# A change to a kernel

A Trainium2 kernel in Tile for eight cores. Each change is traced through the code before it is run; then its result is given, and at the end why.

## The inputs

From the reference program:

~~~python
kernel_name = 'mk_adj_resnorm_d4_adj_r2_e2d566'
~~~

The reference program's inputs, by name, type and shape, before any split over the cores:

~~~text
x: bfloat16 [4096, 128]
adj: bfloat16 [4096, 4096]
L0_gnn_W_in: bfloat16 [128, 128]
L0_gnn_W_out: bfloat16 [128, 128]
L1_gnn_t: bfloat16 [1]
L1_gnn_alpha: bfloat16 [1]
L1_gnn_W: bfloat16 [128, 128]
L1_gnn_b: bfloat16 [128]
L2_gnn_W0: bfloat16 [3, 128, 128]
L2_gnn_b0: bfloat16 [128]
L2_gnn_W1: bfloat16 [3, 128, 128]
L2_gnn_b1: bfloat16 [128]
L3_gnn_beta1: bfloat16 [1]
L3_gnn_beta2: bfloat16 [1]
~~~

## The kernel

This version passes the check below.

~~~python
import heapq
from concourse import mybir
import concourse.bass as bass
from concourse.masks import make_identity
F32 = mybir.dt.float32
BF = mybir.dt.bfloat16
OP = mybir.AluOpType
ACT = mybir.ActivationFunctionType
AX = mybir.AxisListType
NC = 8
N = 4096
R = N // NC
H = 128
NT = R // 128
EPS = 1e-5
SHIFT = 20.0
BETA_MAX = 18.0
PIECE = 0.53
LAND = {2: 1.8, 3: 2.6}
def input_shard_spec():
    return {"adj": (("core_a", "core_b", "hbm"), None)}
def kernel(tc, ins, outs):
    nc = tc.nc
    with tc.sbuf_pool(name="persist", bufs=1) as sb, tc.sbuf_pool(name="work", bufs=4) as wk, \
            tc.psum_pool(name="psum", bufs=1) as ps:
        _body(tc, nc, ins, outs, sb, wk, ps)
class Line:
    def __init__(self):
        self.now, self.n, self.heap, self.free = 0.0, 0, [], {}
    def push(self, gen, at, rank=1, want=None, n=None):
        if n is None:
            self.n += 1
            n = self.n
        heapq.heappush(self.heap, (at, rank, n, gen, want))
    def add(self, gen, after=0.0):
        self.push(gen, self.now + after)
    def run(self):
        while self.heap:
            self.now, rank, n, gen, want = heapq.heappop(self.heap)
            if want:
                free = self.free.get(want[0], 0.0)
                if free > self.now + 1e-6:
                    self.push(gen, free, rank, want, n)
                    continue
                self.free[want[0]] = self.now + want[1]
            try:
                step = next(gen)
            except StopIteration:
                continue
            if isinstance(step, tuple):
                self.push(gen, self.now, step[2], step[:2])
            else:
                self.push(gen, self.now + step)
def on(engine, hop):
    def run(us, issue, wait=True, rank=0):
        yield (engine, us, rank)
        issue()
        if wait:
            yield us + hop
    return run
V, S, T, G = on("V", 0.14), on("S", 0.16), on("T", 0.17), on("G", 0.22)
def _body(tc, nc, ins, outs, sb, wk, ps):
    ps2 = tc.psum_pool(name="psum_small", bufs=1)
    psq = ps2.__enter__()
    adj, x = ins["adj"], ins["x"]
    ve, ac, pe, gp = nc.vector, nc.scalar, nc.tensor, nc.gpsimd
    def acc(name, dt=F32, w=512):
        return ps.tile([128, w], dt, name=name, tag="acc", bufs=4)
    def pq_(name, dt=F32, w=512):
        return psq.tile([128, w], dt, name=name, tag="pq", bufs=3)
    def tp_(name, dt=BF, w=512):
        return psq.tile([128, w], dt, name=name, tag="tp", bufs=1)
    A2 = [sb.tile([128, 2, NT, R], BF, name=f"A{q}") for q in range(NT)]
    A = [A2[c // 2][:, c % 2] for c in range(NC)]
    AT = sb.tile([128, NT, NC, R], BF, name="AT")
    X0 = sb.tile([128, NC, NT, H], BF, name="X0")
    xo = sb.tile([128, NT, H], BF, name="xo")
    ident = sb.tile([128, 128], BF, name="ident")
    make_identity(nc, ident[:])
    for c in range(NC):
        if c == 1:
            pid = nc.sync.partition_id()
            nc.sync.dma_start(out=xo[:], in_=x[bass.ds(pid * R, R), :].rearrange("(p t) f -> p t f", t=NT))
        if c == 0:
            for u in range(0, NT, 2):
                nc.sync.dma_start(out=A[0][:, u:u + 2, :],
                                  in_=adj[:, 0:R].rearrange("(p t) j -> p t j", t=NT)[:, u:u + 2, :])
            continue
        if c == NC - 2:
            nc.sync.dma_start(out=X0[:], in_=x.rearrange("(c p t) f -> p c t f", c=NC, t=NT))
        nc.sync.dma_start(out=A[c],
                          in_=adj[:, c * R:(c + 1) * R].rearrange("(p t) j -> p t j", t=NT))
    def wload(name, ap):
        w = sb.tile([128, H], BF, name=name)
        nc.sync.dma_start(out=w[:], in_=ap)
        return w
    Win = wload("Win", ins["L0_gnn_W_in"][:, :])
    Wout = wload("Wout", ins["L0_gnn_W_out"][:, :])
    W1n = wload("W1n", ins["L1_gnn_W"][:, :])
    sc = sb.tile([128, 3], BF, name="sc")
    for i, nm in enumerate(["L1_gnn_alpha", "L3_gnn_beta1", "L3_gnn_beta2"]):
        nc.sync.dma_start(out=sc[:, i:i + 1], in_=ins[nm][:].unsqueeze(0).to_broadcast([128, 1]))
    b1bc = wload("b1bc", ins["L1_gnn_b"][:].unsqueeze(0).to_broadcast([128, H]))
    Wc = [[wload(f"Wc{l}{k}", ins[f"L2_gnn_W{l}"][k, :, :]) for k in range(3)] for l in range(2)]
    cb = []
    for l in range(2):
        t = sb.tile([128, H], BF, name=f"cb{l}")
        gp.memset(t[:], 0.0)
        nc.sync.dma_start(out=t[0:1, :], in_=ins[f"L2_gnn_b{l}"][:].unsqueeze(0))
        cb.append(t)
    ones = sb.tile([128, 128], BF, name="ones")
    gp.memset(ones[:], 1.0)
    mhalf = sb.tile([128, 2], F32, name="mhalf")
    gp.memset(mhalf[:], -0.5)
    def gbuf(name):
        return [sb.tile([128, NC, 258], BF, name=f"{name}{q}") for q in range(NT)]
    ga, gb_, gc = (gbuf(n) for n in ("ga", "gb", "gc"))
    G1, G2, GT, GH, GT2 = ([g[:, :, 0:H] for g in l] for l in (ga, gb_, gc, ga, gb_))
    GA = [[g[:] for g in l] for l in (gc, ga)]
    FO = [g[:, :, 0:2 * H].rearrange("p c (t f) -> p c t f", t=2) for g in gb_[:2]]
    PA = sb.tile([128, NC, R + 8], BF, name="PA")
    RA = sb.tile([128, NC, R + 8], BF, name="RA")
    nsem = 1 + 4 * 8
    with tc.collective(replica_groups=[list(range(NC))],
                       shared_outs=[g[:] for g in ga + gb_ + gc + [RA]], sems=nsem) as cc:
        semi = iter(cc.sems)
        link = [cc, semi]
        line = Line()
        arrive = {}
        def send(dst, src, key=None):
            if key is not None:
                arrive[key] = line.now + LAND[len(key[0])]
            cc, semi = link
            s = next(semi)
            inc = cc.remote_dma_broadcast_einops(dst, src, remote_sem=s, repeat="R p f -> S p R f")
            cc.wait_inc(s, inc, acquire=[dst])
        rs = sb.tile([128, NT, NC], F32, name="rs")
        with tc.manual_schedule(engines={mybir.EngineType.PE, mybir.EngineType.DVE, mybir.EngineType.Activation}):
            warm = acc("warm")
            for _ in range(16):
                pe.matmul(warm[:, 0:128], lhsT=ident[:], rhs=ident[:], start=True, stop=True)
            yps = {}
            def l0_mm(it, c):
                if it not in yps:
                    yps[it] = acc(f"yp{it}")
                for q in range(NT):
                    pe.matmul(yps[it][:, 0:128], lhsT=X0[:, c, q, :], rhs=AT[:, q, c, it * 128:(it + 1) * 128],
                              start=(q, c) == (0, 0), stop=(q, c) == (NT - 1, NC - 1))
            for c in range(NC):
                if c == NC - 1:
                    for k in range(NC - 1):
                        l0_mm(0, k)
                pts = [(tp_ if t == 3 else pq_)(f"pt{c}_{t}", BF) for t in range(NT)]
                if c == 0:
                    for t in range(NT):
                        for it in range(2):
                            pe.transpose(pts[t][:, it * 128:(it + 1) * 128], A[c][:, it, t:R:NT], ident[:])
                for t in range(NT):
                    pt = pts[t]
                    for it in range(2 if c == 0 else 0, NT):
                        pe.transpose(pt[:, it * 128:(it + 1) * 128], A[c][:, it, t:R:NT], ident[:])
                    csl = PA[:, c, R + 2 * t:R + 2 * t + 2].bitcast(F32)
                    if t % 2:
                        ac.activation(AT[:, t, c, :], pt[:], ACT.Copy, accum_out=csl)
                    else:
                        ve.tensor_scalar(AT[:, t, c, :], pt[:], 1.0, None, op0=OP.mult, op1=OP.add, accum_out=csl)
                pp = acc(f"pp{c}")
                for it in range(NT):
                    pe.matmul(pp[:], lhsT=xo[:, it, :], rhs=A[c][:, it, :], start=it == 0, stop=it == NT - 1)
                ac.activation(PA[:, c, 0:R], pp[:], ACT.Copy)
                for t in range(NT):
                    junk = wk.tile([128, R], BF, name="junk", bufs=2)
                    ve.tensor_scalar(junk[:], A[c][:, t, :], 1.0, None, op0=OP.mult, op1=OP.add,
                                     accum_out=rs[:, t, c:c + 1])
        s = next(semi)
        inc = cc.remote_dma_broadcast_einops(RA[:], PA[:], remote_sem=s, rearrange="R p S f -> S p R f")
        cc.wait_inc(s, inc, acquire=[RA[:]])
        scf = sb.tile([128, 3], F32, name="scf")
        ve.tensor_copy(out=scf[:], in_=sc[:])
        alpha = scf[:, 0:1]
        om_alpha = sb.tile([128, 1], F32, name="om_alpha")
        ve.tensor_scalar(om_alpha[:], alpha, -1.0, 1.0, op0=OP.mult, op1=OP.add)
        deg = sb.tile([128, NT], F32, name="deg")
        ve.tensor_reduce(deg[:], rs[:], axis=AX.X, op=OP.add)
        def guarded_recip(dst, d, cmp, tag):
            z = wk.tile([128, NT], F32, name=f"z{tag}")
            ve.tensor_scalar(z[:], d, 0.0, None, op0=cmp)
            u = wk.tile([128, NT], F32, name=f"u{tag}")
            if cmp == OP.is_le:
                ve.scalar_tensor_tensor(u[:], d, 0.0, z[:], op0=OP.max, op1=OP.add)
            else:
                ve.tensor_tensor(u[:], d, z[:], op=OP.add)
            ve.reciprocal(dst, u[:])
            return z
        rrow = sb.tile([128, NT], F32, name="rrow")
        guarded_recip(rrow[:], deg[:], OP.is_le, "r")
        inv1 = sb.tile([128, NT], F32, name="inv1")
        od = sb.tile([128, NT], F32, name="od")
        ve.tensor_scalar(od[:], deg[:], alpha, om_alpha[:], op0=OP.mult, op1=OP.add)
        z1 = guarded_recip(inv1[:], od[:], OP.is_equal, "o")
        ve.tensor_scalar(z1[:], z1[:], -1.0, 1.0, op0=OP.mult, op1=OP.add)
        ve.tensor_tensor(inv1[:], inv1[:], z1[:], op=OP.mult)
        cdeg = sb.tile([128, NT], F32, name="cdeg")
        ve.tensor_reduce(cdeg[:], RA[:, :, R:R + 8].bitcast(F32).rearrange("p r t -> p t r"), axis=AX.X, op=OP.add)
        rcol = sb.tile([128, NT], F32, name="rcol")
        guarded_recip(rcol[:], cdeg[:], OP.is_le, "c")
        def ln_stats(v, mv):
            st = wk.tile([128, 6], F32, name="st")
            yield from V(0.2, lambda: ve.bn_stats(st[:], v))
            yield from V(0.08, lambda: ve.bn_aggr(mv, st[:]))
        def layernorm(v, dst):
            mv = wk.tile([128, 2], F32, name="mv")
            yield from ln_stats(v, mv[:])
            va = wk.tile([128, 1], F32, name="va")
            yield from V(0.07, lambda: ve.tensor_scalar(va[:], mv[:, 1:2], EPS, None, op0=OP.add))
            rstd = wk.tile([128, 1], F32, name="rstd")
            yield from G(0.51, lambda: gp.tensor_tensor(rstd[:], va[:], mhalf[:, 0:1], op=OP.pow))
            yield from V(0.26, lambda: ve.tensor_scalar(dst, v, mv[:, 0:1], rstd[:], op0=OP.subtract, op1=OP.mult))
        def transposed(dst, src, scale=None):
            p = tp_("tp", BF, 128)[:, 0:128]
            yield from T(0.07, lambda: pe.transpose(p, src, ident[:]))
            kw = {} if scale is None else {"scale": scale}
            yield from S(0.2, lambda: ac.activation(dst, p, ACT.Copy, **kw))
        X1 = sb.tile([128, NT, H], BF, name="X1")
        X1T = sb.tile([128, NT, 128], BF, name="X1T")
        W1T = sb.tile([128, H], BF, name="W1T")
        def l0_main():
            line.add(transposed(W1T[:], W1n[:]))
            for it in range(NT):
                for c in range(NC - 1 if it == 0 else 0, NC):
                    yield from T(PIECE / 2, lambda: l0_mm(it, c), False, 1)
                line.add(l0_tail(it, yps[it]), PIECE / 2 + 0.17)
            yield from main()
        def l0_tail(it, yp):
            yT = wk.tile([128, 128], BF, name="yT")
            yield from S(0.25, lambda: ac.activation(yT[:], yp[:, 0:128], ACT.Copy))
            p1 = pq_("p1")
            yield from T(0.07, lambda: pe.matmul(p1[:, 0:128], lhsT=yT[:], rhs=Win[:], start=True, stop=True))
            v = wk.tile([128, H], F32, name="v0")
            yield from V(0.26, lambda: ve.scalar_tensor_tensor(v[:], p1[:, 0:128], rrow[:, it:it + 1], xo[:, it, :],
                                                               op0=OP.mult, op1=OP.add), False)
            while line.now < 4.0:
                yield 0.1
            p2 = pq_("p2")
            def out_side():
                for r in range(NC):
                    pe.matmul(p2[:, 0:128], lhsT=RA[:, r, it:R:NT], rhs=Wout[:], start=r == 0, stop=r == NC - 1)
            yield from T(0.55, out_side)
            v2 = wk.tile([128, H], F32, name="v2")
            yield from V(0.26, lambda: ve.scalar_tensor_tensor(v2[:], p2[:, 0:128], rcol[:, it:it + 1], v[:],
                                                               op0=OP.mult, op1=OP.add))
            yield from layernorm(v2[:], X1[:, it, :])
            send(G1[it], X1[:, it, :], ("G1", it))
            yield from transposed(X1T[:, it, :], X1[:, it, :], om_alpha[:])
        def prod(G, key, tag, feat_major, emit, pre=None):
            p = [acc(f"{tag}{it}") for it in range(NT)]
            todo = {it: list(range(NT)) for it in range(NT)}
            pq = {}
            while todo:
                pick = [(it, q) for it in todo for q in todo[it] if line.now >= arrive.get((key, q), 1e9)]
                if not pick:
                    yield 0.05
                    continue
                it, q = pick[0]
                first, last = len(todo[it]) == NT, len(todo[it]) == 1
                todo[it].remove(q)
                if last and pre:
                    pq[it] = pq_("pq")[:, 0:128]
                    yield from T(0.14, lambda: pre(it, pq[it]), False, 1)
                def some(cs):
                    for c in cs:
                        a = AT[:, q, c, it * 128:(it + 1) * 128]
                        g = G[q][:, c, :]
                        pe.matmul(p[it][:, 0:128], lhsT=g if feat_major else a, rhs=a if feat_major else g,
                                  start=first and c == 0, stop=last and c == NC - 1)
                for c in range(0, NC, 4):
                    yield from T(PIECE / 2, lambda: some(range(c, c + 4)), False, 1)
                if last:
                    del todo[it]
                    line.add(emit(it, p[it], pq.get(it)), PIECE / 2 + 0.17)
                else:
                    yield PIECE / 2 - 0.1
        X2 = sb.tile([128, NT, H], BF, name="X2")
        X2T = sb.tile([128, NT, 128], BF, name="X2T")
        def pre1(it, pq):
            pe.matmul(pq, lhsT=X1T[:, it, :], rhs=W1T[:], start=True, stop=False)
        def emit1(it, p, pq):
            y = wk.tile([128, 128], BF, name="y1")
            yield from S(0.25, lambda: ac.activation(y[:], p[:, 0:128], ACT.Copy, scale=alpha))
            yield from T(0.07, lambda: pe.matmul(pq, lhsT=y[:], rhs=W1T[:], start=False, stop=True))
            v = wk.tile([128, H], F32, name="v0")
            yield from V(0.26, lambda: ve.scalar_tensor_tensor(v[:], pq, inv1[:, it:it + 1], b1bc[:],
                                                               op0=OP.mult, op1=OP.add))
            v2 = wk.tile([128, H], F32, name="v2")
            yield from V(0.2, lambda: ve.scalar_tensor_tensor(v2[:], v[:], 0.0, X1[:, it, :], op0=OP.max, op1=OP.add))
            yield from layernorm(v2[:], X2[:, it, :])
            send(G2[it], X2[:, it, :], ("G2", it))
            yield from transposed(X2T[:, it, :], X2[:, it, :])
        Hh = sb.tile([128, NT, H], BF, name="Hh")
        HhT = sb.tile([128, NT, 128], BF, name="HhT")
        def cheb(l, Gin, kin, Gt, kt, xT, tail):
            T1 = sb.tile([128, NT, H], BF, name=f"T1_{l}")
            T1T = sb.tile([128, NT, 128], BF, name=f"T1T_{l}")
            def emit_a(it, p, _):
                yield from V(0.26, lambda: ve.tensor_copy(out=T1[:, it, :], in_=p[:, 0:128]))
                send(Gt[it], T1[:, it, :], (kt, it))
                yield from transposed(T1T[:, it, :], T1[:, it, :])
            def pre_b(it, pq):
                pe.matmul(pq, lhsT=ones[:], rhs=cb[l][:], start=True, stop=False)
                pe.matmul(pq, lhsT=xT[:, it, :], rhs=Wc[l][0][:], start=False, stop=False)
                pe.matmul(pq, lhsT=T1T[:, it, :], rhs=Wc[l][1][:], start=False, stop=False)
            def emit_b(it, p, pq):
                t2 = wk.tile([128, 128], BF, name="t2")
                yield from V(0.26, lambda: ve.scalar_tensor_tensor(t2[:], p[:, 0:128], 2.0, xT[:, it, :],
                                                                   op0=OP.mult, op1=OP.subtract))
                yield from T(0.07, lambda: pe.matmul(pq, lhsT=t2[:], rhs=Wc[l][2][:], start=False, stop=True))
                line.add(elu_exp(pq, e := wk.tile([128, H], F32, name="ee")))
                yield from tail(it, pq, e, p)
            def elu_exp(pq, e):
                m = wk.tile([128, H], F32, name="em")
                yield from S(0.25, lambda: ac.activation(m[:], pq, ACT.Relu, scale=-1.0))
                yield from S(0.2, lambda: ac.activation(e[:], m[:], ACT.Exp, scale=-1.0), False)
            yield from prod(Gin, kin, f"ca{l}_", False, emit_a)
            yield from prod(Gt, kt, f"cb{l}_", True, emit_b, pre_b)
        def tail_h(it, pq, e, p):
            r = wk.tile([128, H], F32, name="er")
            yield from V(0.26, lambda: ve.tensor_scalar(r[:], pq, 0.0, -1.0, op0=OP.max, op1=OP.add))
            yield 0.22
            yield from V(0.25, lambda: ve.tensor_tensor(Hh[:, it, :], e[:], r[:], op=OP.add))
            send(GH[it], Hh[:, it, :], ("GH", it))
            yield from transposed(HhT[:, it, :], Hh[:, it, :])
        XN = [sb.tile([128, NT, 258], BF, name=f"XN{l}") for l in range(2)]
        XB = [sb.tile([128, NT, 128], BF, name=f"XB{l}") for l in range(2)]
        epsrow = sb.tile([128, 2], F32, name="epsrow")
        gp.memset(epsrow[:, 0:1], 0.0)
        gp.memset(epsrow[:, 1:2], EPS)
        bh = sb.tile([128, 1], F32, name="bh")
        ve.tensor_scalar(bh[:], scf[:, 1:2], float(H) ** -0.5, None, op0=OP.mult)
        for l in range(2):
            gp.memset(XN[l][:, :, 256:258], 1.0)
        mine = {}
        def attn_send(l, it, xn, bank):
            p = bank[:, 256:320].bitcast(BF)
            yield from T(0.07, lambda: pe.transpose(p, xn, ident[:]))
            if l == 0:
                yield from S(0.2, lambda: ac.activation(XN[l][:, it, 0:128], p, ACT.Copy, scale=float(H) ** -0.5), False)
            else:
                yield from V(0.2, lambda: ve.tensor_copy(out=XN[l][:, it, 0:128], in_=p))
            if l == 0:
                yield from S(0.2, lambda: ac.activation(XB[l][:, it, :], p, ACT.Copy, scale=bh[:]), False)
            else:
                yield from V(0.17, lambda: ve.tensor_scalar(XB[l][:, it, :], XN[l][:, it, 0:128], scf[:, 2:3], None,
                                                            op0=OP.mult), False)
            send(GA[l][it], XN[l][:, it, :], (f"GA{l}", it))
            mine[l, it] = line.now + 0.3
        def tail_x3(it, pq, e, p):
            r = wk.tile([128, H], F32, name="er")
            yield from V(0.26, lambda: ve.scalar_tensor_tensor(r[:], pq, 0.0, X2[:, it, :], op0=OP.max, op1=OP.add))
            v = wk.tile([128, H], F32, name="v2")
            yield 0.22
            yield from V(0.2, lambda: ve.tensor_tensor(v[:], r[:], e[:], op=OP.add))
            mv = wk.tile([128, 2], F32, name="mv")
            yield from ln_stats(v[:], mv[:])
            ab = wk.tile([128, 2], F32, name="ab")
            yield from V(0.07, lambda: ve.scalar_tensor_tensor(ab[:], mv[:, 1:2].to_broadcast([128, 2]),
                                                               1e-24 * EPS / H, epsrow[:], op0=OP.max, op1=OP.add))
            rs2 = wk.tile([128, 2], F32, name="rs2")
            yield from G(0.51, lambda: gp.tensor_tensor(rs2[:, 0:1], ab[:, 0:1], mhalf[:, 0:1], op=OP.pow))
            line.add(x3_norm(it, v, mv, ab, rs2))
            xn = wk.tile([128, H], BF, name="xn")
            yield from V(0.26, lambda: ve.tensor_scalar(xn[:], v[:], mv[:, 0:1], rs2[:, 0:1], op0=OP.subtract,
                                                        op1=OP.mult))
            yield from attn_send(0, it, xn[:], p)
        def x3_norm(it, v, mv, ab, rs2):
            yield from G(0.51, lambda: gp.tensor_tensor(rs2[:, 1:2], ab[:, 1:2], mhalf[:, 0:1], op=OP.pow))
            yield from V(0.26, lambda: ve.tensor_scalar(XN[0][:, it, 128:256], v[:], mv[:, 0:1], rs2[:, 1:2],
                                                        op0=OP.subtract, op1=OP.mult), False)
        def masks():
            for g in range(NC):
                q, c = g // 2, 4 * (g % 2)
                for u in range(0, 4, 2):
                    yield from V(0.35, lambda: ve.tensor_scalar(
                        A[g][:, u:u + 2, :], AT[:, q, c + u:c + u + 2, :], 0.0, 1e-30, op0=OP.is_gt, op1=OP.max),
                        False, 2)
                    yield 1.1
        def main():
            yield from prod(G1, "G1", "a1_", True, emit1, pre1)
            line.add(masks(), 2.0)
            yield from cheb(0, G2, "G2", GT, "T1", X2T, tail_h)
            yield from cheb(1, GH, "GH", GT2, "T2", HhT, tail_x3)
            yield from attn((tail_a, tail_b))
        X4 = sb.tile([128, NT, H], BF, name="X4")
        scores = {}
        def score_bank():
            if not scores:
                ps2.__exit__(None, None, None)
                scores["ctx"] = tc.psum_pool(name="psum_scores", bufs=1, reuse_waits="tile")
                scores["pool"] = scores["ctx"].__enter__()
            return scores["pool"]
        def attn(tails):
            po, Ps, done = {}, {}, {}
            todo = [(l, it, q) for l in range(2) for it in range(NT) for q in range(NT)]
            total, groups = len(todo), []
            count = {}
            def score(l, it, q):
                s_ = score_bank().tile([128, NC, 128], F32, name="s", tag="s", bufs=2)
                for c in range(NC):
                    pe.matmul(s_[:, c, :], lhsT=GA[l][q][:, c, 0:128], rhs=XB[l][:, it, :], start=True, stop=True)
                return s_
            def soft(n, s_):
                l, it, q = groups[n]
                e = wk.tile([128, NC, 128], BF, name="e", bufs=3)
                P = wk.tile([128, NC, 128], BF, name="P", bufs=4)
                parts = 2 if n >= total - 2 else 1
                for u in range(parts):
                    k = slice(NC // parts * u, NC // parts * (u + 1))
                    yield from S(0.905 if parts == 1 else 0.48, lambda: ac.activation(
                        e[:, k, :], s_[:, k, :], ACT.Exp, bias=-SHIFT), False, 1)
                    if u == parts - 1:
                        done[n] = line.now + 0.95 / parts
                    yield 1.05 if parts == 1 else 0.63
                    b = slice(u, u + 1) if parts == 2 else slice(0, 2)
                    four = [t[:].rearrange("p (b k) i -> p b k i", b=2)[:, b] for t in (P, e)]
                    yield from V(0.61 / parts, lambda: ve.tensor_tensor(
                        four[0], four[1], A2[q][:, b, :, 128 * it:128 * (it + 1)], op=OP.min), u == parts - 1)
                Ps[n] = P
            def pv(n):
                l, it, q = groups[n]
                k = count[l, it] = count.get((l, it), 0) + 1
                if k == 1:
                    po[l, it] = acc(f"po{l}_{it}")
                for c in range(NC):
                    pe.matmul(po[l, it][:, 0:129], lhsT=Ps[n][:, c, :], rhs=GA[l][q][:, c, 128:257],
                              start=k == 1 and c == 0, stop=k == NT and c == NC - 1)
            def may_score(l, it, q):
                n = len(groups) - 2
                need = [mine.get((l, it), 1e9), arrive.get((f"GA{l}", q), 1e9), done.get(n, 1e9) if n >= 0 else 0.0]
                return line.now >= max(need)
            nv = 0
            while nv < total:
                n = len(groups)
                ready = [g for g in todo if may_score(*g)] if n - nv < 4 else []
                if ready:
                    todo.remove(ready[0])
                    groups.append(ready[0])
                    yield ("T", PIECE, 1)
                    s_ = score(*ready[0])
                    line.add(soft(n, s_), PIECE + 0.17)
                    yield PIECE
                elif nv in Ps:
                    yield ("T", PIECE, 1)
                    pv(nv)
                    l, it, q = groups[nv]
                    nv += 1
                    yield PIECE
                    if count[l, it] == NT:
                        line.add(tails[l](it, po[l, it]), 0.17)
                else:
                    yield 0.05
        def tail_a(it, p):
            rz = wk.tile([128, 1], F32, name="rz")
            yield from V(0.07, lambda: ve.reciprocal(rz[:], p[:, 128:129]))
            z = wk.tile([128, H], F32, name="ya")
            yield from V(0.2, lambda: ve.tensor_scalar(z[:], p[:, 0:128], rz[:], None, op0=OP.mult))
            y = XN[1][:, it, 128:256]
            yield from V(0.2, lambda: ve.scalar_tensor_tensor(y, z[:], 0.3, z[:], op0=OP.mult, op1=OP.max))
            sq = wk.tile([128, H], F32, name="sq")
            ss = wk.tile([128, 2], F32, name="ss")
            yield from V(0.26, lambda: ve.scalar_tensor_tensor(sq[:], y, 1.0, y, op0=OP.mult, op1=OP.mult,
                                                               accum_out=ss[:, 0:1]))
            yield from V(0.07, lambda: ve.tensor_scalar(ss[:, 1:2], ss[:, 0:1], 1e-24, None, op0=OP.max))
            rn = wk.tile([128, 1], F32, name="rn")
            yield from G(0.51, lambda: gp.tensor_tensor(rn[:], ss[:, 1:2], mhalf[:, 0:1], op=OP.pow))
            xn = wk.tile([128, H], BF, name="xn")
            yield from V(0.17, lambda: ve.tensor_scalar(xn[:], y, rn[:], None, op0=OP.mult))
            yield from attn_send(1, it, xn[:], p)
        def tail_b(it, p):
            rz = wk.tile([128, 1], F32, name="rz")
            yield from V(0.07, lambda: ve.reciprocal(rz[:], p[:, 128:129]), False)
            y = wk.tile([128, H], F32, name="ya")
            z = wk.tile([128, H], F32, name="yz")
            yield from S(0.25, lambda: ac.activation(z[:], p[:, 0:128], ACT.Relu, scale=0.7))
            yield from V(0.26, lambda: ve.scalar_tensor_tensor(y[:], p[:, 0:128], 0.3, z[:], op0=OP.mult, op1=OP.add))
            v2 = wk.tile([128, H], F32, name="v2")
            yield from V(0.2, lambda: ve.scalar_tensor_tensor(v2[:], y[:], rz[:], XN[0][:, it, 128:256],
                                                              op0=OP.mult, op1=OP.add))
            yield from layernorm(v2[:], X4[:, it, :])
            h, u = divmod(it, 2)
            send(FO[h][:, :, u, :], X4[:, it, :])
            if u == 1:
                nc.sync.dma_start(
                    out=outs[0].rearrange("(c p t) f -> p c t f", c=NC, t=NT)[:, :, 2 * h:2 * h + 2, :], in_=FO[h])
        E = mybir.EngineType
        with tc.manual_schedule(engines={E.PE, E.DVE, E.Activation, E.Pool}):
            line.add(l0_main())
            line.run()
        pss, ps3 = scores["pool"], scores["ctx"]
        big = sb.tile([1, 2], F32, name="big")
        ve.tensor_scalar(big[:], scf[0:1, 1:3], -1.0, None, op0=OP.mult)
        ve.tensor_tensor(big[:], big[:], scf[0:1, 1:3], op=OP.max)
        ve.tensor_tensor(big[:, 0:1], big[:, 0:1], big[:, 1:2], op=OP.max)
        flag = sb.tile([1, 1], mybir.dt.int32, name="flag")
        ve.tensor_scalar(flag[:], big[:, 0:1], BETA_MAX, None, op0=OP.is_gt)
    def row_max_attn(l, tail):
        S = AT[:, 0:2].rearrange("p q c i -> p (q c i)").bitcast(F32)
        P = X0[:].rearrange("p c t f -> p (c t f)")
        for it in range(NT):
            for g in range(NC):
                q, c = g // 2, 4 * (g % 2)
                s_ = acc("rs")
                pe.matmul(s_[:], lhsT=XN[l][:, it, 0:128], rhs=GA[l][q][:, c:c + 4, 0:128], start=True, stop=True)
                mt = pss.tile([128, 4, 128], BF, name="mt", tag="s", bufs=2)
                for k in range(4):
                    pe.transpose(mt[:, k, :], A[g][:, k, it * 128:(it + 1) * 128], ident[:])
                sg = S[:, g * R:(g + 1) * R]
                m = wk.tile([128, R], F32, name="P", bufs=4)
                ve.tensor_scalar(m[:], mt[:].rearrange("p k i -> p (k i)"), 0.5, None, op0=OP.is_gt)
                ve.scalar_tensor_tensor(sg, s_[:], scf[:, 1 + l:2 + l], m[:], op0=OP.mult, op1=OP.mult)
                ve.tensor_scalar(m[:], m[:], 1e9, -1e9, op0=OP.mult, op1=OP.add)
                ve.tensor_tensor(sg, sg, m[:], op=OP.add)
            nmx = wk.tile([128, 1], F32, name="ss")
            ve.tensor_reduce(nmx[:], S, axis=AX.X, op=OP.max)
            ve.tensor_scalar(nmx[:], nmx[:], -1.0, None, op0=OP.mult)
            ac.activation(P, S, ACT.Exp, bias=nmx[:])
            po = acc("rpo")
            for g in range(NC):
                q, c = g // 2, 4 * (g % 2)
                pt = pss.tile([128, R], BF, name="rpt", tag="s", bufs=2)
                for k in range(4):
                    j = g * R + k * 128
                    pe.transpose(pt[:, k * 128:(k + 1) * 128], P[:, j:j + 128], ident[:])
                ve.tensor_copy(out=PA[:, g, 0:R], in_=pt[:])
                for k in range(4):
                    pe.matmul(po[:, 0:129], lhsT=PA[:, g, k * 128:(k + 1) * 128], rhs=GA[l][q][:, c + k, 128:257],
                              start=g == 0 and k == 0, stop=g == 7 and k == 3)
            for _ in tail(it, po):
                pass
    redo = nc.values_load(flag[0:1, 0:1], min_val=0, max_val=1)
    with tc.If(redo > 0):
        with tc.collective(replica_groups=[list(range(NC))], shared_outs=[g[:] for g in ga + gb_[:2]], sems=8) as cc2:
            link[:] = [cc2, iter(cc2.sems)]
            row_max_attn(0, tail_a)
            row_max_attn(1, tail_b)
    ps3.__exit__(None, None, None)
~~~

## The check

Each version is built for the chip and then run in the instruction-level simulator with its race detector on. The run must end, and the outputs must be finite and agree with the reference within bounds. A version can fail by a data race, a semaphore race, a deadlock, NaN or inf, wrong values, a read of memory that it has not written, or a refusal by the build. The simulator fills memory that was never written with NaN and refuses most reads of bytes that still belong to an earlier tile. Tile gives a tile its slot at its first write; tiles of one tag take their slots in the order in which the code first writes them, while other ready work may be reordered; a deadlock over slots is found when the kernel is built.

## Change 1, to the kernel above

~~~diff
--- before.py
+++ after.py
@@ -16,7 +16,7 @@
 SHIFT = 20.0
 BETA_MAX = 18.0
 PIECE = 0.53
-LAND = {2: 1.8, 3: 2.6}
+LAND = 1.8
 def input_shard_spec():
     return {"adj": (("core_a", "core_b", "hbm"), None)}
 def kernel(tc, ins, outs):
@@ -120,7 +120,7 @@
     FO = [g[:, :, 0:2 * H].rearrange("p c (t f) -> p c t f", t=2) for g in gb_[:2]]
     PA = sb.tile([128, NC, R + 8], BF, name="PA")
     RA = sb.tile([128, NC, R + 8], BF, name="RA")
-    nsem = 1 + 4 * 8
+    nsem = 1 + 4 * 10
     with tc.collective(replica_groups=[list(range(NC))],
                        shared_outs=[g[:] for g in ga + gb_ + gc + [RA]], sems=nsem) as cc:
         semi = iter(cc.sems)
@@ -129,7 +129,7 @@
         arrive = {}
         def send(dst, src, key=None):
             if key is not None:
-                arrive[key] = line.now + LAND[len(key[0])]
+                arrive[key] = line.now + LAND
             cc, semi = link
             s = next(semi)
             inc = cc.remote_dma_broadcast_einops(dst, src, remote_sem=s, repeat="R p f -> S p R f")
@@ -318,7 +318,9 @@
                 yield from tail(it, pq, e, p)
             def elu_exp(pq, e):
                 m = wk.tile([128, H], F32, name="em")
-                yield from S(0.25, lambda: ac.activation(m[:], pq, ACT.Relu, scale=-1.0))
+                yield from S(0.25, lambda: ac.activation(m[:], pq, ACT.Relu, scale=-1.0), False)
+                reads.append(pq)
+                yield 0.4
                 yield from S(0.2, lambda: ac.activation(e[:], m[:], ACT.Exp, scale=-1.0), False)
             yield from prod(Gin, kin, f"ca{l}_", False, emit_a)
             yield from prod(Gt, kt, f"cb{l}_", True, emit_b, pre_b)
@@ -339,6 +341,7 @@
         for l in range(2):
             gp.memset(XN[l][:, :, 256:258], 1.0)
         mine = {}
+        reads = []
         def attn_send(l, it, xn, bank):
             p = bank[:, 256:320].bitcast(BF)
             yield from T(0.07, lambda: pe.transpose(p, xn, ident[:]))
@@ -351,13 +354,14 @@
             else:
                 yield from V(0.17, lambda: ve.tensor_scalar(XB[l][:, it, :], XN[l][:, it, 0:128], scf[:, 2:3], None,
                                                             op0=OP.mult), False)
-            send(GA[l][it], XN[l][:, it, :], (f"GA{l}", it))
+            send(GA[l][it][:, :, 0:128], XN[l][:, it, 0:128], (f"GA{l}", it))
             mine[l, it] = line.now + 0.3
         def tail_x3(it, pq, e, p):
             r = wk.tile([128, H], F32, name="er")
-            yield from V(0.26, lambda: ve.scalar_tensor_tensor(r[:], pq, 0.0, X2[:, it, :], op0=OP.max, op1=OP.add))
+            yield from V(0.26, lambda: ve.scalar_tensor_tensor(r[:], pq, 0.0, X2[:, it, :], op0=OP.max, op1=OP.add), False)
+            reads.append(pq)
+            yield 0.62
             v = wk.tile([128, H], F32, name="v2")
-            yield 0.22
             yield from V(0.2, lambda: ve.tensor_tensor(v[:], r[:], e[:], op=OP.add))
             mv = wk.tile([128, 2], F32, name="mv")
             yield from ln_stats(v[:], mv[:])
@@ -374,7 +378,8 @@
         def x3_norm(it, v, mv, ab, rs2):
             yield from G(0.51, lambda: gp.tensor_tensor(rs2[:, 1:2], ab[:, 1:2], mhalf[:, 0:1], op=OP.pow))
             yield from V(0.26, lambda: ve.tensor_scalar(XN[0][:, it, 128:256], v[:], mv[:, 0:1], rs2[:, 1:2],
-                                                        op0=OP.subtract, op1=OP.mult), False)
+                                                        op0=OP.subtract, op1=OP.mult))
+            send(GA[0][it][:, :, 128:258], XN[0][:, it, 128:258], ("GV0", it))
         def masks():
             for g in range(NC):
                 q, c = g // 2, 4 * (g % 2)
@@ -402,9 +407,8 @@
             todo = [(l, it, q) for l in range(2) for it in range(NT) for q in range(NT)]
             total, groups = len(todo), []
             count = {}
-            def score(l, it, q):
-                s_ = score_bank().tile([128, NC, 128], F32, name="s", tag="s", bufs=2)
-                for c in range(NC):
+            def score(s_, cs, l, it, q):
+                for c in cs:
                     pe.matmul(s_[:, c, :], lhsT=GA[l][q][:, c, 0:128], rhs=XB[l][:, it, :], start=True, stop=True)
                 return s_
             def soft(n, s_):
@@ -424,15 +428,17 @@
                     yield from V(0.61 / parts, lambda: ve.tensor_tensor(
                         four[0], four[1], A2[q][:, b, :, 128 * it:128 * (it + 1)], op=OP.min), u == parts - 1)
                 Ps[n] = P
-            def pv(n):
+            def pv(n, cs):
                 l, it, q = groups[n]
-                k = count[l, it] = count.get((l, it), 0) + 1
-                if k == 1:
+                k = count[l, it] = count.get((l, it), 0) + (0 in cs)
+                if k == 1 and 0 in cs:
                     po[l, it] = acc(f"po{l}_{it}")
-                for c in range(NC):
+                for c in cs:
                     pe.matmul(po[l, it][:, 0:129], lhsT=Ps[n][:, c, :], rhs=GA[l][q][:, c, 128:257],
                               start=k == 1 and c == 0, stop=k == NT and c == NC - 1)
             def may_score(l, it, q):
+                if len(reads) < 3 * NT:
+                    return False
                 n = len(groups) - 2
                 need = [mine.get((l, it), 1e9), arrive.get((f"GA{l}", q), 1e9), done.get(n, 1e9) if n >= 0 else 0.0]
                 return line.now >= max(need)
@@ -443,18 +449,17 @@
                 if ready:
                     todo.remove(ready[0])
                     groups.append(ready[0])
-                    yield ("T", PIECE, 1)
-                    s_ = score(*ready[0])
-                    line.add(soft(n, s_), PIECE + 0.17)
-                    yield PIECE
+                    s_ = score_bank().tile([128, NC, 128], F32, name="s", tag="s", bufs=2)
+                    for c in range(0, NC, 4):
+                        yield from T(PIECE / 2, lambda: score(s_, range(c, c + 4), *ready[0]), False, 1)
+                    line.add(soft(n, s_), PIECE / 2 + 0.17)
                 elif nv in Ps:
-                    yield ("T", PIECE, 1)
-                    pv(nv)
+                    for c in range(0, NC, 4):
+                        yield from T(PIECE / 2, lambda: pv(nv, range(c, c + 4)), False, 1)
                     l, it, q = groups[nv]
                     nv += 1
-                    yield PIECE
                     if count[l, it] == NT:
-                        line.add(tails[l](it, po[l, it]), 0.17)
+                        line.add(tails[l](it, po[l, it]), PIECE / 2 + 0.17)
                 else:
                     yield 0.05
         def tail_a(it, p):
@@ -467,7 +472,9 @@
             sq = wk.tile([128, H], F32, name="sq")
             ss = wk.tile([128, 2], F32, name="ss")
             yield from V(0.26, lambda: ve.scalar_tensor_tensor(sq[:], y, 1.0, y, op0=OP.mult, op1=OP.mult,
-                                                               accum_out=ss[:, 0:1]))
+                                                               accum_out=ss[:, 0:1]), False)
+            send(GA[1][it][:, :, 128:258], XN[1][:, it, 128:258], ("GV1", it))
+            yield 0.4
             yield from V(0.07, lambda: ve.tensor_scalar(ss[:, 1:2], ss[:, 0:1], 1e-24, None, op0=OP.max))
             rn = wk.tile([128, 1], F32, name="rn")
             yield from G(0.51, lambda: gp.tensor_tensor(rn[:], ss[:, 1:2], mhalf[:, 0:1], op=OP.pow))
@@ -537,7 +544,7 @@
                 pass
     redo = nc.values_load(flag[0:1, 0:1], min_val=0, max_val=1)
     with tc.If(redo > 0):
-        with tc.collective(replica_groups=[list(range(NC))], shared_outs=[g[:] for g in ga + gb_[:2]], sems=8) as cc2:
+        with tc.collective(replica_groups=[list(range(NC))], shared_outs=[g[:] for g in ga + gb_[:2]], sems=12) as cc2:
             link[:] = [cc2, iter(cc2.sems)]
             row_max_attn(0, tail_a)
             row_max_attn(1, tail_b)
~~~

### Trace

1. The hunks, in order.
- `LAND` becomes the scalar 1.8, and `send` adds it without the key-length lookup. This is trace-time arithmetic for `arrive`.
- `nsem` goes from 33 to 41.
- `elu_exp`: the Relu is issued with `False`, then `reads.append(pq)`, then `yield 0.4`.
- A new list `reads`. `attn_send` now sends columns 0:128 only.
- `tail_x3`: the read of `pq` is issued with `False`, appended to `reads`, then `yield 0.62`.
- `x3_norm` waits for its write and sends columns 128:258 under `GV0`.
- `score` and `pv` take a range `cs`. The `s` tile is made in the loop, and each job is issued in two halves of four chunks.
- `may_score` returns False until `len(reads)` is 12.
- `tail_a` sends 128:258 under `GV1`. `sems` of `cc2` goes from 8 to 12.

2. Semaphores: does `next(semi)` run out? The main body makes one RA send plus four each of G1, G2, T1, GH, T2, GA0, GV0, GA1, GV1 and FO: 1 + 40 = 41. In the redo, `row_max_attn(0, tail_a)` makes 4 GV1 and 4 GA1, and `row_max_attn(1, tail_b)` makes 4 FO: 12. Both are exact, and each semaphore serves one send and one wait.

3. `LAND`: it is used only in `send`, where the indexing is gone. Keys G1, G2, T1, GH and T2 have length 2 and already used 1.8, so the products keep their timing. Only GA0 and GA1 move, from 2.6 to 1.8. `arrive` chooses the trace order; the real order comes from `cc.wait_inc(..., acquire=[dst])`.

4. Who writes the bytes that `score` and `pv` read? `score` reads `GA[l][q][:, c, 0:128]`, covered by the GA send. `pv` reads 128:257, covered by 128:258 of the GV send. The source columns 256:258 are set by `gp.memset(XN[l][:, :, 256:258], 1.0)` before the run. For layer 0, columns 128:256 come from the `tensor_scalar` in `x3_norm`, for layer 1 from `y = XN[1][:, it, 128:256]` in `tail_a`; both are issued before their sends. The shapes are [128, 8, 130] and [128, 130], and the 128-wide form is the one that the G1 sends use.

5. Can `pv` be traced before the GV0 send? `may_score` does not ask for GV0, so timing decides. `x3_norm` is added after the first pow. Its own path is about 0.73 for the pow and 0.40 for the write, so the send follows at about 1.1, later with queueing on G or V. The GA0 path from the same point is xn 0.40, transpose 0.24 and copies of about 0.4, so its send falls near 1.0, and arrival is at 2.8. Then come the score 0.53, 0.17, the exponential and 1.05, and the min: `Ps[n]` exists near 5.5. GV0 would have to slip by more than 4 µs. Eight pows of 0.51 total 4.1 µs over all four tails, and the last `it` gates its own `q` through the same queue. The order holds with margin.

6. GV1: the send is issued in `tail_a` before the clamp, the pow, xn and `attn_send`, hence before GA1 of the same `it`. Any `pv` of layer 1 on that `q` follows GA1's arrival.

7. Can a peer's send overwrite bytes still being read? GV0 lands in `gc` columns 128:258 and GV1 in `ga` columns 128:258. G1, GH and GT use only 0:128 there, so no earlier reader exists. GA0 into `gc` 0:128 follows receipt of every T2, which peers send after finishing their GT product. GA1 into `ga` 0:128 follows receipt of every GA0, which follows each peer's GH reads. In the redo the same `ga` bytes are written as before, under `cc2`, whose `shared_outs` lists `ga`.

8. `psum_small` is closed at the first `score_bank()`. Are its tiles still to be read? Reads recorded: four Relus for l=0, four for l=1, four in `tail_x3`: 12 = 3·NT. With `wait=False` the helper returns right after `issue()`, so the append means that the reader has been traced. `tail_h` reads are not counted, but they precede the GH sends on which `cheb(1)` depends. The `tp` tiles of HhT and T1_1 are consumed before `pre_b` ends. The gate fills whatever `attn` does, since the tails run in `line` and the loop yields 0.05. So the close comes after all readers, and `reuse_waits="tile"` orders the new banks.

9. `e` in `tail_x3`: is Exp still traced before its reader? Formerly Relu held 0.25 + 0.16 = 0.41, now 0.40; formerly the tail held 0.26 + 0.14 + 0.22 = 0.62, now 0.62. The margin is no smaller. `soft` cannot get between the last Relu and Exp, since its first exponential follows a score of 0.53 plus 0.17.

10. Closures and halves. `lambda: score(s_, range(c, c + 4), *ready[0])` is called inside `yield from` while `c` is 0 or 4. For `pv`, `nv` rises only after both halves. First trip: cs = 0..3, count 0 → 1, `acc` made, start at c = 0. Second half: `0 in cs` is False, so k stays 1 and no new tile is made. Last trip: k = 4 in both halves, stop at c = 7. The tail is added after the second half, so `count == NT` is read once all eight matmuls are traced.

11. PSUM between halves: other PE work may fall there. An `s` tile is 8·128·4 = 4096 bytes, two banks; two of them make four, beside four `acc` banks. Intervening transposes go to `bank[:, 256:320]` of a finished accumulator. The Trainium skill's PSUM page says a first matmul clears the written-bits of its own bank and quadrants only, so the open `po` group in another bank keeps its sums. Each score chunk is its own start/stop pair, complete at once.

12. Slots: `score` n needs `done[n-2]`, so the old `s` reader is traced first. P has four slots and `n - nv < 4` keeps pv(n−4) traced earlier. `po[1, it]` reuses a `po[0, ·]` slot only after a score that needed `mine[1, it]`, set after that bank's transpose and copies. No cycle appears.

13. Nothing traced fails. The riskiest new access is `pv` reading columns 128:257, not gated on GV0; the line that closes it is `send(GA[0][it][:, :, 128:258], ...)`, several microseconds ahead of `Ps[n] = P` in trace order. The close of the small pool is covered by the count of 12. The forecast is a pass, with some doubt left over the timed trace order.

Verdict before the run: it passes the check (chance of passing: 80 in 100).

### Result

The version passed the check.

## Why change 1 passed

A near version deadlocked:

~~~text
concourse.bass_interp.DeadlockException: Deadlock detected!
Core 0, ins I-1808, BassTilePoolBoundary (release boundary of pool psum_small) from kernel.py::397 deadlocked waiting for instruction I-1836, InstTensorScalarPtr from kernel.py::358 to complete in instruction I-1808
Core 0, ins I-1808, BassTilePoolBoundary (release boundary of pool psum_small) from kernel.py::397 deadlocked waiting for instruction I-1850, InstActivation from kernel.py::321 to complete in instruction I-1808
Core 0, ins I-1808, BassTilePoolBoundary (release boundary of pool psum_small) from kernel.py::397 deadlocked waiting for instruction I-1826, InstMatmult from kernel.py::316 to complete in instruction I-1808
[cut]
~~~

From that version to this one:

~~~diff
--- before.py
+++ after.py
@@ -319,5 +319,7 @@
             def elu_exp(pq, e):
                 m = wk.tile([128, H], F32, name="em")
-                yield from S(0.25, lambda: ac.activation(m[:], pq, ACT.Relu, scale=-1.0))
+                yield from S(0.25, lambda: ac.activation(m[:], pq, ACT.Relu, scale=-1.0), False)
+                reads.append(pq)
+                yield 0.4
                 yield from S(0.2, lambda: ac.activation(e[:], m[:], ACT.Exp, scale=-1.0), False)
             yield from prod(Gin, kin, f"ca{l}_", False, emit_a)
@@ -340,4 +342,5 @@
             gp.memset(XN[l][:, :, 256:258], 1.0)
         mine = {}
+        reads = []
         def attn_send(l, it, xn, bank):
             p = bank[:, 256:320].bitcast(BF)
@@ -356,7 +359,8 @@
         def tail_x3(it, pq, e, p):
             r = wk.tile([128, H], F32, name="er")
-            yield from V(0.26, lambda: ve.scalar_tensor_tensor(r[:], pq, 0.0, X2[:, it, :], op0=OP.max, op1=OP.add))
+            yield from V(0.26, lambda: ve.scalar_tensor_tensor(r[:], pq, 0.0, X2[:, it, :], op0=OP.max, op1=OP.add), False)
+            reads.append(pq)
+            yield 0.62
             v = wk.tile([128, H], F32, name="v2")
-            yield 0.22
             yield from V(0.2, lambda: ve.tensor_tensor(v[:], r[:], e[:], op=OP.add))
             mv = wk.tile([128, 2], F32, name="mv")
@@ -434,4 +438,6 @@
                               start=k == 1 and c == 0, stop=k == NT and c == NC - 1)
             def may_score(l, it, q):
+                if len(reads) < 3 * NT:
+                    return False
                 n = len(groups) - 2
                 need = [mine.get((l, it), 1e9), arrive.get((f"GA{l}", q), 1e9), done.get(n, 1e9) if n >= 0 else 0.0]
~~~

The place most likely to break is the first `score_bank()`. Its `ps2.__exit__` closes `psum_small`, the pool that holds the `pq` tiles. The pool's release boundary waits for every reader and writer of those tiles. `manual_schedule` keeps PE, DVE, Activation and Pool in trace order, so no such reader or writer may be traced behind work on its engine that waits for the boundary; a boundary traced after all of them rules that out.

The near version shows the reverse. Boundary I-1808 waits for I-1836, I-1850 and I-1826, all with higher ids. Counted from the hunk headers, lines 358, 321 and 316 of that version are the `r` instruction of `tail_x3`, the Relu of `elu_exp` and the last matmul of `emit_b`. The boundary stands ahead of work that it waits for. The message does not name the engine that closes the circle.

Here `may_score` returns False while `len(reads) < 3 * NT`. The twelve entries are eight Relus (four per layer) and four `tail_x3` reads, each appended just after `issue()`. The `emit_b` matmul is traced before both readers are. `tail_h` reads precede the GH sends that `cheb(1)` needs. So the close follows the `pq` readers by a count and a dependence, not by modelled time.

The starting kernel has no such count. There the key "GA0" took 2.6 from `LAND` and `score_bank()` ran only after a PE slot was granted, and that later close likely kept the order. Its timing with 1.8 alone: not run. The rule comes from the code and the message.

On a chip. No chip run of this version is shown, and a pass in the simulator leaves that open.

The trace in hindsight. The forecast was right. Step 8 decided it: it named the early close of `psum_small`, counted 12 reads and saw that the append follows `issue()`.

Step 5 has false numbers. "copies of about 0.4" is 0.20 up to the send, since with `False` the second copy only waits for the first. So the send "near 1.0" falls at 0.84, "arrival is at 2.8" is 2.64 (0.40 + 0.24 + 0.20 + 1.8), and `Ps[n]`, "near 5.5", is 5.14 (2.64 + 0.70 + 1.05 + 0.75). The margin over GV0 at 1.13 is then 4.01: "more than 4 µs" still holds, but it falls short of the eight pows' 4.08. The conclusion stands, since two of the eight are the tail's own and at most six others, 3.06, can delay the second. These are unloaded times.

The pass settles the doubt about timed trace order for this build.

To carry over. When a change makes the first use of a reopened PSUM pool earlier under a manual schedule, check that every reader and writer of the closed pool's tiles is traced before the close, by a count or a dependence and not by modelled arrival times.
